# A change to a kernel

A Trainium2 kernel in raw Bass. Each change is traced through the code before it is run; then its result is given, and at the end why.

## The inputs

From the reference program:

~~~python
kernel_name = 'mk_macaron_d1_jaxref_r4_484ca6'
~~~

The reference program's inputs, by name, type and shape:

~~~text
L0_attn_x: float32 [32, 512, 256]
L0_attn_Wq: float32 [256, 256]
L0_attn_Wk: float32 [256, 256]
L0_attn_Wv: float32 [256, 256]
L0_attn_Wf: float32 [256, 256]
L0_attn_g_norm_w: float32 [64]
L0_attn_Wo: float32 [256, 256]
L0_ffn_m1: float32 [256, 64]
L0_ffn_m2: float32 [64, 16, 64]
L0_ffn_mb: float32 [16, 64]
L0_ffn_w1: float32 [256, 16, 64]
L0_ffn_w2: float32 [64, 16, 256]
L0_ffn_b2: float32 [256]
~~~

## The kernel

This version passes the check below. Parts that the changes do not touch are left out, as marked.

~~~python
from contextlib import ExitStack
import concourse.bass as bass
from concourse import mybir
P = 128
class Tile:
    def __init__(self, n0, base, tiles, i=None, unroll=2):
        self.n = n0 if i is None else i * unroll + n0
        self.row = self.n - base
        self.slot = n0 % 2
        self.half = n0 // 2 if i is None else i * (unroll // 2) + n0 // 2
        self.ring = n0 % 4
        self.chunk = (n0 - base) % 4
        self.seq = (n0 - base) // 4 if i is None else i * (unroll // 4) + (n0 - base) // 4
        self.last = base + tiles
    def has(self, lag):
        return not isinstance(self.n, int) or 0 <= self.n - lag < self.last
def after(eng, sem, tile, lag=0):
    if tile.has(lag):
        eng.wait_ge(sem, tile.n + (1 - lag))
def after_dma(eng, sems, tile, lag=0):
    if tile.has(lag):
        eng.wait_ge(sems[tile.slot], tile.half * 16 + 16 * (1 - lag // 2))
def after_ring_dma(eng, sems, tile, lag=0):
    if tile.has(lag):
        eng.wait_ge(sems[tile.ring], tile.seq * 16 + 16 * (1 - lag // 4))
def pipeline(eng, stages, tiles, base, unroll, longest_lag):
    stages = [(*entry, 0)[:3] for entry in stages]
    low = min(o for _, o, _ in stages)
    high = max(o for _, o, _ in stages)
    def step(s, i=None):
        for stage, offset, extra in stages:
            if i is not None or 0 <= s + offset < tiles + extra:
                stage(Tile(base + s + offset, base, tiles, i, unroll))
    start = -(-(longest_lag - low) // unroll) * unroll
    trips = max((tiles - high - start) // unroll, 0)
    for s in range(-high, start):
        step(s)
    if trips:
        with eng.Fori(0, trips) as i:
            for s in range(unroll):
                step(start + s, i)
    for s in range(start + trips * unroll, tiles - low):
        step(s)
def build(nc, a, out, tiles, d_model, d_ff, d2, d_low, heads):
    f32, f16, bf16 = mybir.dt.float32, mybir.dt.float16, mybir.dt.bfloat16
    ALU = mybir.AluOpType
    ACT = mybir.ActivationFunctionType
    AX = mybir.AxisListType
    KD = d_model // P
    KF = d_ff // P
    GROUPS = d_ff // d2
    BANK = 512
    EPS = 1e-5
    S_LOW = 64.0
    S_UP = 64.0
    S_DOWN = 16.0
    FFN_SCALE = 0.5 / (S_UP * S_DOWN)
    FLOOR = -3.0e38
    FAR_BELOW = -(2.0 ** 40)
    S_ATT = 64.0
    HD = d_model // heads
    PAIRS = d_model // P
    CHUNKS = 4
    GATE = 1.0 / 8.0
    QK_SCALE = float(HD) ** -0.5
    MIDDLE = P // 2
    ctx = ExitStack()
    with ctx:
# ... lines 69 to 74 left out
        def four(name):
            return [sem(f"{name}{r}") for r in range(4)]
        def psum(scope, name, cols, dt=f32):
            return scope.enter_context(nc.psum_tensor(name, [P, cols], dt))
        ident16 = sb("ident16", [P, P], f16)
        far_ident = sb("far_ident", [P, P], bf16)
        w1_hl = sb("w1_hl", [P, 2, KD, d_ff], f16)
        w2_hl = sb("w2_hl", [P, 2, KF, d_model], f16)
        m1_hl = sb("m1_hl", [P, 2, KD, P], f16)
        m2_high2 = sb("m2_high2", [P, d_ff], f16)
        m2_low_mb = sb("m2_low_mb", [P, d_ff], f16)
# ... lines 86 to 91 left out
        wqkfv_hl = sb("wqkfv_hl", [P, 2, KD, 4 * d_model], f16)
        wo_hl = sb("wo_hl", [P, 2, KD, d_model], f16)
        ramp16 = sb("ramp16", [P, P], f16)
        late16 = sb("late16", [P, P], f16)
        early16 = sb("early16", [P, P], f16)
# ... lines 97 to 106 left out
        xn_hl = sb("xn_hl", [P, 2, 2, d_model], f16)
        xT_hl = sb("xT_hl", [P, 4, 2, KD, P], f16)
        step = sb("step", [P, GROUPS, d2 + 2], bf16)
        low_h1 = sb("low_h1", [P, 2, P], f16)
# ... lines 111 to 119 left out
        with ExitStack() as staging:
            def st(name, shape, dt=f32):
                return staging.enter_context(nc.sbuf_tensor(name, shape, dt))
            w1_f = st("w1_f", [P, KD, d_ff])
            w2_f = st("w2_f", [P, KF, d_model])
            m1_f = st("m1_f", [P, KD, P])
# ... lines 126 to 128 left out
            mb_parts = st("mb_parts", [1, 3, d_ff], f16)
            b2_f = st("b2_f", [P, d_model])
            wqkfv_f = st("wqkfv_f", [P, KD, 4, d_model])
            wo_f = st("wo_f", [P, KD, d_model])
# ... lines 133 to 135 left out
            with nc.Block() as block:
# ... lines 137 to 165 left out
                def _(pool):
                    nc.gpsimd.memset(ident16[:, :], 0.0).then_inc(ident_zeroed, 1)
                    pool.wait_ge(ident_zeroed, 1)
                    nc.gpsimd.affine_select(out=ident16[:, :], in_=ident16[:, :], compare_op=ALU.not_equal,
# ... lines 170 to 210 left out
                def _(act):
                    nc.scalar.preload_act_table_set("natural_log_exp_and_others")
                    act.wait_ge(loaded["m1"], 32)
                    nc.scalar.activation(m1_hl[:, 0], m1_f[:, :, :], ACT.Copy, scale=S_LOW).then_inc(highs_made, 1)
                    act.wait_ge(loaded["m2"], 32)
                    nc.scalar.activation(m2_high2[:, :], m2_f[:, :], ACT.Copy, scale=S_LOW).then_inc(highs_made, 1)
                    act.wait_ge(loaded["w1"], 16)
                    nc.scalar.activation(w1_hl[:, 0], w1_f[:, :, :], ACT.Copy, scale=S_UP).then_inc(highs_made, 1)
                    act.wait_ge(loaded["w2"], 32)
                    nc.scalar.activation(w2_hl[:, 0], w2_f[:, :, :], ACT.Copy, scale=S_DOWN).then_inc(highs_made, 1)
                    act.wait_ge(loaded["b2"], 16)
                    nc.scalar.activation(half_b2[:, :], b2_f[:, :], ACT.Copy, scale=0.5).then_inc(highs_made, 1)
                    act.wait_ge(loaded["wqkfv"], 64)
                    nc.scalar.activation(wqkfv_hl[:, 0], wqkfv_f[:, :, :, :].rearrange("p k n d -> p k (n d)"),
                                         ACT.Copy, scale=S_ATT).then_inc(highs_made, 1)
                    act.wait_ge(wo_scaled, 1)
                    nc.scalar.activation(wo_hl[:, 0], wo_f[:, :, :], ACT.Copy, scale=S_ATT).then_inc(highs_made, 1)
# ... lines 228 to 266 left out
        class Norm:
# ... lines 268 to 282 left out
            def aggregate(self, dve, t):
                if isinstance(t.n, int):
# ... lines 285 to 296 left out
            def high(self, act, t):
# ... lines 298 to 300 left out
                nc.scalar.activation(xn_hl[:, t.slot, 0], xc[:, t.slot], ACT.Copy,
# ... lines 302 to 307 left out
            def transpose(self, pe, t, xT_ps):
                after(pe, self.low_made, t)
                after(pe, self.xT_made, t, lag=1)
                for part in range(2):
                    for k in range(KD):
                        at = (part * KD + k) * P
                        last = nc.tensor.transpose(xT_ps[:, at:at + P],
                                                   xn_hl[:, t.slot, part, k * P:(k + 1) * P], ident16[:, :])
                last.then_inc(self.xT_done, 1)
            def evacuate(self, act, t, xT_ps):
                after(act, self.xT_done, t)
                nc.scalar.activation(xT_hl[:, t.ring], xT_ps, ACT.Copy).then_inc(self.xT_made, 1)
        def three(dst, left, right, blocks):
            last = None
            for k in range(blocks):
                for lp, rp in ((0, 0), (0, 1), (1, 0)):
                    last = nc.tensor.matmul(dst, left(lp, k), right(rp, k), start=(k == 0 and lp == rp),
                                            stop=(k == blocks - 1 and lp == 1))
            return last
        def ffn_phase(src, dst, base):
# ... lines 328 to 337 left out
            xT_ps = front_ps[:, 0:BANK // 2].bitcast(f16)
            low_ps = front_ps[:, BANK // 2:BANK // 2 + P]
            PER_BANK = BANK // P
            low_hl = fb("low_hl", [P, 2, P], f16)
            runmax = fb("runmax", [P, d_ff])
            unpicked = fb("unpicked", [P, 2, d_ff], bf16)
            midT_hl = fb("midT_hl", [P, 2, 2, KF, P], f16)
            with nc.Block() as block:
                @block.sync
                def _(sp):
                    def load_residual(t):
                        after(sp, out_made, t, lag=2)
                        sp.dma_start(x_res[:, t.slot], src_t[t.row]).then_inc(res_loaded[t.slot], 16)
                    def store(t):
                        after(sp, out_made, t)
                        sp.dma_start(dst_t[t.row], x_out[:, t.slot]).then_inc(out_stored[t.slot], 16)
                    pipeline(sp, [(lambda t: norm.load(sp, t, src_t), 6), (load_residual, 0), (store, -2)],
# ... lines 355 to 358 left out
                def _(pool):
# ... lines 360 to 363 left out
                    pipeline(pool, [(lambda t: norm.centre(pool, t), 5), (add_bias, -1)],
                             tiles, base, UNROLL, LONGEST_LAG)
                @block.scalar
                def _(act):
# ... lines 368 to 372 left out
                    def low_high(t):
                        after(act, low_done, t)
                        after(act, logits_done, t, lag=2)
                        nc.scalar.activation(low_hl[:, t.slot], low_ps, ACT.Copy).then_inc(low_high_made, 1)
                        nc.scalar.activation(low_h1[0:d_low, t.slot], low_ps[0:d_low, :],
                                             ACT.Copy).then_inc(low_h1_made, 1)
# ... lines 379 to 381 left out
                    pipeline(act, [(lambda t: norm.high(act, t), 4), (low_high, 2), (mid_high, 0),
# ... lines 383 to 385 left out
                def _(dve):
# ... lines 387 to 419 left out
                    pipeline(dve, [(finish, -2), (lambda t: norm.stats(dve, t), 5),
# ... lines 421 to 425 left out
                def _(pe):
                    def mask_logits(t):
# ... lines 428 to 430 left out
                        for c in range(2):
# ... lines 432 to 434 left out
                            last = nc.tensor.matmul(logits_ps[:, cols], low_h1[:, t.slot], m2_low_mb[:, cols],
                                                    start=False, stop=True)
                        last.then_inc(logits_done, 1)
                    def up(t):
                        after(pe, mid_low_made, t, lag=2)
                        for c in range(KF):
                            cols = slice(c * P, (c + 1) * P)
                            for k in range(KD):
                                for wp, xp in ((0, 0), (0, 1), (1, 0)):
                                    nc.tensor.matmul(mid_ps[t.slot][:, cols], w1_hl[:, wp, k, cols],
                                                     xT_hl[:, t.ring, xp, k],
                                                     start=(c % PER_BANK == 0 and k == 0 and wp == xp),
                                                     stop=False, skip_group_check=True)
                    def pick(t):
                        after(pe, unpicked_made, t)
                        for c in range(KF):
                            cols = slice(c * P, (c + 1) * P)
                            last = nc.tensor.matmul(mid_ps[t.slot][:, cols], unpicked[:, t.slot, cols],
                                                    far_ident[:, :], start=False, stop=True,
                                                    skip_group_check=True)
                        last.then_inc(mid_picked, 1)
                    def low_rank(t):
# ... lines 457 to 459 left out
                        three(low_ps, lambda p, k: m1_hl[:, p, k], lambda p, k: xT_hl[:, t.ring, p, k],
                              KD).then_inc(low_done, 1)
# ... lines 462 to 471 left out
                    pipeline(pe, [(mask_logits, 1), (low_rank, 2), (up, 0), (pick, 0), (transpose_x, 3),
# ... lines 473 to 475 left out
        def project_phase(src, projected):
            src_t = src.rearrange("(t p) d -> t p d", p=P)
            base, UNROLL, LONGEST_LAG = 0, 4, 4
            D = d_model
# ... lines 480 to 483 left out
            xT_ps = [b[:, :].bitcast(f16)[:, 0:2 * D] for b in bank_xT]
            qkfv_out = scope.enter_context(nc.sbuf_tensor("qkfv_out", [P, 4, 4, D], f32))
# ... lines 486 to 488 left out
            qkfv_stored = four("qkfv_stored")
            with nc.Block() as block:
                @block.sync
                def _(sp):
                    def store(t):
                        after(sp, swish_made, t)
                        after(sp, fv_scaled, t)
                        sp.dma_start(projected[t.row], qkfv_out[:, t.ring]).then_inc(qkfv_stored[t.ring], 16)
                    pipeline(sp, [(lambda t: norm.load(sp, t, src_t), 6), (store, 0)],
# ... lines 498 to 501 left out
                def _(pool):
                    pipeline(pool, [(lambda t: norm.centre(pool, t), 5)], tiles, base, UNROLL, LONGEST_LAG)
                @block.vector
                def _(dve):
# ... lines 506 to 508 left out
                    pipeline(dve, [(lambda t: norm.stats(dve, t), 5), (low, 4),
# ... lines 510 to 512 left out
                def _(act):
# ... lines 514 to 517 left out
                    def swish(t):
                        after(act, qk_projected, t)
                        after_ring_dma(act, qkfv_stored, t, lag=4)
                        nc.scalar.activation(qkfv_out[:, t.ring, 0:2],
                                             bank_qk[t.slot][:, :].rearrange("p (n d) -> p n d", n=2),
                                             ACT.Silu, scale=1.0 / S_ATT).then_inc(swish_made, 1)
                    def scale_fv(t):
                        after(act, fv_projected, t)
                        nc.scalar.activation(qkfv_out[:, t.ring, 2:4],
                                             bank_fv[t.slot][:, :].rearrange("p (n d) -> p n d", n=2),
                                             ACT.Copy, scale=1.0 / S_ATT).then_inc(fv_scaled, 1)
                    pipeline(act, [(lambda t: norm.high(act, t), 4), (evacuate_xT, 2), (swish, 0), (scale_fv, 0)],
                             tiles, base, UNROLL, LONGEST_LAG)
                @block.tensor
                def _(pe):
                    def transpose_x(t):
                        norm.transpose(pe, t, xT_ps[t.slot])
                    def project_qk(t):
                        after(pe, norm.xT_made, t)
                        after(pe, swish_made, t, lag=2)
                        for a in range(PAIRS):
                            cols = slice(a * P, (a + 1) * P)
                            three(bank_qk[t.slot][:, cols], lambda p, k: wqkfv_hl[:, p, k, cols],
                                  lambda p, k: xT_hl[:, t.ring, p, k], KD)
                        three(bank_qk[t.slot][:, D:2 * D], lambda p, k: xT_hl[:, t.ring, p, k],
                              lambda p, k: wqkfv_hl[:, p, k, D:2 * D], KD).then_inc(qk_projected, 1)
                    def project_fv(t):
                        after(pe, fv_scaled, t, lag=2)
                        three(bank_fv[t.slot][:, :], lambda p, k: xT_hl[:, t.ring, p, k],
                              lambda p, k: wqkfv_hl[:, p, k, 2 * D:4 * D], KD).then_inc(fv_projected, 1)
                    pipeline(pe, [(project_qk, 0), (transpose_x, 3), (project_fv, 0)],
                             tiles, base, UNROLL, LONGEST_LAG)
            scope.close()
        def attention_phase(src, projected, dst):
            src_t = src.rearrange("(t p) d -> t p d", p=P)
            dst_t = dst.rearrange("(t p) d -> t p d", p=P)
            base, UNROLL, LONGEST_LAG = 0, 4, 6
            D = d_model
            scope = ExitStack()
            def fb(name, shape, dt=f32):
                return scope.enter_context(nc.sbuf_tensor(name, shape, dt))
            bank_logits = psum(scope, "bank_logits", BANK)
            bank_pair = psum(scope, "bank_pair", 2 * BANK)
            bank_T = psum(scope, "bank_T", BANK)
            bank_state = psum(scope, "bank_state", BANK)
            bank_G = psum(scope, "bank_G", BANK)
# ... lines 564 to 570 stand in the diff
            qkv = fb("qkv", [P, 4, 3, D])
            gate = fb("gate", [P, 4, D])
            absgate = fb("absgate", [P, 2, D])
            lnone = fb("lnone", [P, 2, D])
            logsig = fb("logsig", [P, 2, D])
            gate_hl = fb("gate_hl", [P, 4, 2, D], f16)
            keep = fb("keep", [P, 4, D])
            expG = fb("expG", [P, 4, D])
            expnG = fb("expnG", [P, 2, D])
            decay_rows = fb("decay_rows", [P, 4, D])
            decay_own = fb("decay_own", [P, 4, D])
            decay_col = fb("decay_col", [P, 4, PAIRS])
            St = fb("St", [P, 4, D])
            kT_StT = fb("kT_StT", [P, 4, 2, PAIRS, P])
            PtT = fb("PtT", [P, 2, PAIRS, P])
            masked = fb("masked", [P, 2, 2, 2, PAIRS * P])
            logit = fb("logit", [P, 2, D])
            minus_top = fb("minus_top", [P, 2, heads])
            prob = fb("prob", [P, 2, D])
            total = fb("total", [P, 2, heads])
            inv_total = fb("inv_total", [P, 2, heads])
            Pt = fb("Pt", [P, 2, D])
            state = fb("state", [P, 2, 2, PAIRS, P])
            state_sum = fb("state_sum", [P, 2, PAIRS, P])
            o_raw = fb("o_raw", [P, 2, D])
            o_sq = fb("o_sq", [P, 2, D])
            o_sum = fb("o_sum", [P, 2, heads])
            o_sum_eps = fb("o_sum_eps", [P, 2, heads])
            o_rms = fb("o_rms", [P, 2, heads])
            o_norm = fb("o_norm", [P, 2, D])
            o_hl = fb("o_hl", [P, 2, 2, D], f16)
# ... lines 602 to 607 stand in the diff
                "decay_col_done", "decay_col_made", "St_made", "T_done", "T_made",
                "A_done", "B_done", "AB_masked", "L_done", "logit_made", "minus_top_made", "prob_made",
# ... lines 610 to 616 stand in the diff
            def pairs_of(ap):
                return ap.rearrange("p (a c) -> p a c", a=PAIRS)
            def per_head(ap):
                return ap.rearrange("p (h a) -> p h a", a=1).broadcast_to([P, heads, HD])
            LATER = range(1, CHUNKS)
            EARLIER = range(0, CHUNKS - 1)
            def after_chunk(eng, sem, t, counted, lag=0):
                chunk = (t.chunk - lag) % CHUNKS
                if chunk in counted and t.has(lag):
                    seq = t.seq + (t.chunk - lag) // CHUNKS
                    eng.wait_ge(sem, seq * len(counted) + chunk - counted[0] + 1)
            def after_last_chunk(eng, sem, t, counted, lag):
                if (t.chunk - lag) % CHUNKS not in counted:
                    lag += 1
                after_chunk(eng, sem, t, counted, lag)
            with nc.Block() as block:
                @block.sync
                def _(sp):
                    def load_gate(t):
                        after(sp, S["gate_logsig"], t, lag=4)
                        sp.dma_start(gate[:, t.ring], projected[t.row, :, 3]).then_inc(gate_loaded[t.ring], 16)
                    def load_qkv(t):
                        after(sp, S["o_done"], t, lag=4)
                        sp.dma_start(qkv[:, t.ring], projected[t.row, :, 0:3]).then_inc(qkv_loaded[t.ring], 16)
                    def load_residual(t):
                        after(sp, S["att_res_added"], t, lag=2)
                        sp.dma_start(x_res[:, t.slot], src_t[t.row]).then_inc(res_loaded[t.slot], 16)
# ... lines 644 to 650 stand in the diff
                @block.gpsimd
                def _(pool):
                    def gate_low(t):
                        after(pool, S["gate_high"], t)
                        nc.gpsimd.tensor_tensor(gate_hl[:, t.ring, 1], logsig[:, t.slot], gate_hl[:, t.ring, 0],
                                                ALU.subtract).then_inc(S["gate_low"], 1)
                    def own_decay(t):
                        if t.chunk:
                            after_chunk(pool, S["decay_rows_made"], t, LATER)
                            after_chunk(pool, S["Hk_made"], t, LATER, lag=4)
                            nc.gpsimd.tensor_tensor(
                                pairs_of(decay_own[:, t.ring]), pairs_of(decay_rows[:, t.ring]),
                                own_head[:, :].rearrange("p (a c) -> p a c", a=1).broadcast_to([P, PAIRS, P]),
                                ALU.mult).then_inc(S["decay_own_made"], 1)
                    def weight(t):
                        after(pool, S["prob_made"], t)
                        after(pool, S["PtT_done"], t, lag=2)
                        nc.gpsimd.tensor_tensor(Pt[:, t.slot], prob[:, t.slot], expG[:, t.ring],
                                                ALU.mult).then_inc(S["Pt_made"], 1)
                    def rms(t):
                        after(pool, S["o_sum_made"], t)
                        nc.gpsimd.tensor_tensor(o_sum_eps[:, t.slot], o_sum[:, t.slot],
                                                eps_sum_col[:, :].broadcast_to([P, heads]),
                                                ALU.add).then_inc(S["o_sum_eps_made"], 1)
                        after(pool, S["o_sum_eps_made"], t)
                        nc.gpsimd.tensor_tensor(o_rms[:, t.slot], o_sum_eps[:, t.slot],
                                                minus_half[:, :].broadcast_to([P, heads]),
                                                ALU.pow).then_inc(S["o_rms_made"], 1)
                        after(pool, S["o_rms_made"], t)
                        after(pool, S["o_low_made"], t, lag=2)
                        nc.gpsimd.tensor_tensor(heads_of(o_norm[:, t.slot]), heads_of(o_raw[:, t.slot]),
                                                per_head(o_rms[:, t.slot]), ALU.mult).then_inc(S["o_norm_made"], 1)
                    pipeline(pool, [(rms, -2), (weight, 0), (gate_low, 4), (own_decay, 2)],
                             tiles, base, UNROLL, LONGEST_LAG)
                @block.scalar
                def _(act):
                    nc.scalar.preload_act_table_set("natural_log_exp_and_others")
                    def gate_abs(t):
                        after_ring_dma(act, gate_loaded, t)
                        nc.scalar.activation(absgate[:, t.slot], gate[:, t.ring], ACT.Abs
                                             ).then_inc(S["gate_abs"], 1)
                    def gate_softplus(t):
# ... lines 693 to 699 left out
                    def gate_high(t):
# ... lines 701 to 703 left out
                        nc.scalar.activation(gate_hl[:, t.ring, 0], logsig[:, t.slot], ACT.Copy
                                             ).then_inc(S["gate_high"], 1)
                        after(act, S["St_made"], t, lag=4)
                        nc.scalar.activation(keep[:, t.ring], logsig[:, t.slot], ACT.Exp, scale=GATE
                                             ).then_inc(S["keep_made"], 1)
                    def exp_sums(t):
                        after(act, S["G_done"], t)
                        after(act, S["St_made"], t, lag=2)
                        nc.scalar.activation(expnG[:, t.slot], G_ps, ACT.Exp, scale=-1.0
                                             ).then_inc(S["expnG_made"], 1)
                        after(act, S["Pt_made"], t, lag=4)
                        nc.scalar.activation(expG[:, t.ring], G_ps, ACT.Exp).then_inc(S["expG_made"], 1)
                        if t.chunk:
                            after_chunk(act, S["decay_own_made"], t, LATER, lag=4)
                            nc.scalar.activation(decay_rows[:, t.ring], decay_ps, ACT.Exp
                                                 ).then_inc(S["decay_rows_made"], 1)
                            after_chunk(act, S["decay_col_done"], t, LATER)
                            after_chunk(act, S["Hv_made"], t, LATER, lag=4)
                            nc.scalar.activation(decay_col[:, t.ring], col_ps, ACT.Exp
                                                 ).then_inc(S["decay_col_made"], 1)
                    def evacuate_T(t):
                        after(act, S["T_done"], t)
                        after(act, S["B_done"], t, lag=4)
                        nc.scalar.activation(kT_StT[:, t.ring],
                                             bank_T[:, :].rearrange("p (n a t) -> p n a t", n=2, a=PAIRS),
                                             ACT.Copy).then_inc(S["T_made"], 1)
                    def softmax_exp(t):
                        after(act, S["minus_top_made"], t)
                        after(act, S["Pt_made"], t, lag=2)
                        after(act, S["inv_total_made"], t, lag=2)
                        for h in range(heads):
                            cols = slice(h * HD, (h + 1) * HD)
                            last = nc.scalar.activation(prob[:, t.slot, cols], logit[:, t.slot, cols], ACT.Exp,
                                                        bias=minus_top[:, t.slot, h:h + 1],
                                                        accum_out=total[:, t.slot, h:h + 1])
                        last.then_inc(S["prob_made"], 1)
                    def evacuate_PtT(t):
                        after(act, S["PtT_done"], t)
                        after(act, S["o_done"], t, lag=2)
                        nc.scalar.activation(PtT[:, t.slot], pairs_of(PtT_ps), ACT.Copy).then_inc(S["PtT_made"], 1)
                    def square(t):
                        after(act, S["o_raw_made"], t)
                        after(act, S["o_sum_made"], t, lag=2)
                        nc.scalar.activation(o_sq[:, t.slot], o_raw[:, t.slot], ACT.Square
# ... lines 748 to 762 stand in the diff
                def _(dve):
                    def gate_logsig(t):
                        after(dve, S["gate_ln"], t)
                        after(dve, S["gate_low"], t, lag=2)
                        after(dve, S["keep_made"], t, lag=2)
                        nc.vector.scalar_tensor_tensor(logsig[:, t.slot], gate[:, t.ring], 0.0, lnone[:, t.slot],
                                                       ALU.min, ALU.subtract).then_inc(S["gate_logsig"], 1)
                    def make_St(t):
                        after(dve, S["expnG_made"], t)
                        after(dve, S["keep_made"], t)
                        after(dve, S["o_done"], t, lag=4)
                        nc.vector.scalar_tensor_tensor(St[:, t.ring], keep[:, t.ring], 1.0, expnG[:, t.slot],
                                                       ALU.subtract, ALU.mult, reverse0=True
                                                       ).then_inc(S["St_made"], 1)
                    def mask_AB(t):
                        has_A, has_B = t.has(0), t.has(2)
                        which = slice(0 if has_A else 1, 2 if has_B else 1)
                        count = which.stop - which.start
                        after(dve, S["A_done"], t)
                        after(dve, S["B_done"], t, lag=2)
                        after(dve, S["L_done"], t, lag=2)
                        after(dve, S["o_done"], t, lag=4)
                        nc.vector.tensor_tensor(
                            masked[:, t.slot, :, which].rearrange("p z b (a t) -> p z (b a) t", a=PAIRS),
                            pair_ps[:, :, which].rearrange("p z b (a t) -> p z (b a) t", a=PAIRS),
                            causal[:, :].rearrange("p (z b t) -> p z b t", z=1, b=1
                                                   ).broadcast_to([P, 2, count * PAIRS, P]),
                            ALU.mult).then_inc(S["AB_masked"], 1)
                    def scale_logits(t):
                        after(dve, S["L_done"], t)
                        after(dve, S["expG_made"], t)
                        after(dve, S["prob_made"], t, lag=2)
                        nc.vector.scalar_tensor_tensor(logit[:, t.slot], L_ps, QK_SCALE,
                                                       expG[:, t.ring], ALU.mult, ALU.mult
                                                       ).then_inc(S["logit_made"], 1)
                        after(dve, S["logit_made"], t)
                        nc.vector.tensor_reduce(minus_top[:, t.slot], heads_of(logit[:, t.slot]), AX.X, ALU.max,
                                                negate=True).then_inc(S["minus_top_made"], 1)
# ... lines 801 to 816 left out
                    def decay_Hk(t):
                        if t.chunk:
# ... lines 819 to 821 left out
                            nc.vector.tensor_tensor(state[:, t.slot, 0], state_sum[:, 0],
                                                    pairs_of(decay_own[:, t.ring]), ALU.mult
                                                    ).then_inc(S["Hk_made"], 1)
                    def decay_Hv(t):
                        if t.chunk:
# ... lines 827 to 829 left out
                            for a in range(PAIRS):
                                last = nc.vector.scalar_tensor_tensor(
                                    state[:, t.slot, 1, a], state_sum[:, 1, a], decay_col[:, t.ring, a:a + 1],
                                    own_head[:, :], ALU.mult, ALU.mult)
                            last.then_inc(S["Hv_made"], 1)
                    def divide_o(t):
                        after(dve, S["o_done"], t)
                        after(dve, S["inv_total_made"], t)
                        after(dve, S["o_norm_made"], t, lag=2)
                        nc.vector.tensor_tensor(heads_of(o_raw[:, t.slot]), heads_of(o_ps),
                                                per_head(inv_total[:, t.slot]), ALU.mult
                                                ).then_inc(S["o_raw_made"], 1)
# ... lines 842 to 845 left out
                    def o_low(t):
                        after(dve, S["o_high_made"], t)
                        nc.vector.tensor_tensor(o_hl[:, t.slot, 1], o_norm[:, t.slot], o_hl[:, t.slot, 0],
                                                ALU.subtract).then_inc(S["o_low_made"], 1)
                    def finish(t):
                        after(dve, S["proj_done"], t)
                        after_dma(dve, res_loaded, t)
                        after_dma(dve, out_stored, t, lag=2)
                        nc.vector.scalar_tensor_tensor(x_out[:, t.slot], out_ps, HD ** 0.5 / S_ATT,
                                                       x_res[:, t.slot], ALU.mult, ALU.add
                                                       ).then_inc(S["att_res_added"], 1)
                    pipeline(dve, [(divide_o, -2), (decay_Hv, 0), (sum_squares, -2), (scale_logits, 0),
# ... lines 858 to 861 left out
                def _(pe):
                    def transpose_kSt(t):
                        after_ring_dma(pe, qkv_loaded, t)
                        after(pe, S["St_made"], t)
                        after(pe, S["T_made"], t, lag=1)
                        for n, rows in enumerate((qkv[:, t.ring, 1], St[:, t.ring])):
                            for a in range(PAIRS):
                                at = (n * PAIRS + a) * P
                                last = nc.tensor.transpose(bank_T[:, at:at + P], rows[:, a * P:(a + 1) * P],
                                                           ident32[:, :])
                        last.then_inc(S["T_done"], 1)
                    def head_products(which, left, right, done):
                        for z in range(2):
                            rows = slice(z * HD, (z + 1) * HD)
                            for a in range(PAIRS):
                                last = nc.tensor.matmul(pair_ps[:, z, which, a * P:(a + 1) * P],
                                                        left(rows, a), right(rows, a), start=True, stop=True)
                        last.then_inc(done, 1)
                    def products_A(t):
                        after(pe, S["T_made"], t)
                        after(pe, S["AB_masked"], t, lag=1)
                        qT = pairs_of(qkv[:, t.ring, 0])
                        head_products(0, lambda r, a: kT_StT[r, t.ring, 0, a], lambda r, a: qT[r, a], S["A_done"])
                    def products_B(t):
                        after(pe, S["PtT_made"], t)
                        pe.wait_ge(S["AB_masked"], t.n + 2)
                        head_products(1, lambda r, a: kT_StT[r, t.ring, 1, a], lambda r, a: PtT[r, t.slot, a],
                                      S["B_done"])
                    def with_state(t, dst, left, which, made, inner, right, done):
                        after_chunk(pe, made, t, LATER)
                        for a in range(PAIRS):
                            if t.chunk:
                                nc.tensor.matmul(dst[:, a * P:(a + 1) * P], left[:, a],
                                                 state[:, t.slot, which, a], start=True, stop=True)
                            for z in range(2):
                                at = a * P + z * HD
                                last = nc.tensor.matmul(dst[:, at:at + HD], inner[:, z, a * P:(a + 1) * P],
                                                        right[:, at:at + HD], start=(t.chunk == 0),
                                                        stop=True,
                                                        skip_group_check=True)
                        last.then_inc(done, 1)
                    def logits(t):
                        after(pe, S["AB_masked"], t)
                        after_last_chunk(pe, S["decay_col_made"], t, LATER, lag=-1)
                        after(pe, S["logit_made"], t, lag=1)
                        with_state(t, L_ps, pairs_of(qkv[:, t.ring, 0]), 0, S["Hk_made"], masked[:, t.slot, :, 0],
                                   St[:, t.ring], S["L_done"])
# ... lines 909 to 915 stand in the diff
                        if t.chunk < CHUNKS - 1:
                            after_last_chunk(pe, S["state_sum_made"], t, EARLIER, lag=1)
                            k, v = qkv[:, t.ring, 1], qkv[:, t.ring, 2]
                            for n, (left, right) in enumerate(((k, St[:, t.ring]), (St[:, t.ring], v))):
                                for a in range(PAIRS):
                                    cols = slice(a * P, (a + 1) * P)
                                    at = (n * PAIRS + a) * P
                                    last = nc.tensor.matmul(bank_state[:, at:at + P], left[:, cols], right[:, cols],
                                                            start=True, stop=True)
                            last.then_inc(S["update_done"], 1)
                    def log_gate_sums(t):
                        after(pe, S["gate_low"], t)
                        after(pe, S["expG_made"], t, lag=1)
                        after_last_chunk(pe, S["decay_rows_made"], t, LATER, lag=1)
                        now = gate_hl[:, t.ring]
                        past = gate_hl[:, (t.ring - 1) % 4]
                        for part in range(2):
                            last = nc.tensor.matmul(G_ps, ramp16[:, :], now[:, part],
                                                    start=(part == 0), stop=(part == 1))
                        if t.chunk:
                            terms = [(late16, past), (early16, now)]
                            for n, (ones, gates) in enumerate(terms):
                                for part in range(2):
                                    last = nc.tensor.matmul(decay_ps, ones[:, :], gates[:, part],
                                                            start=(n == 0 and part == 0), stop=(n == 1 and part == 1))
                        last.then_inc(S["G_done"], 1)
                        if t.chunk:
                            after(pe, S["logit_made"], t, lag=2)
                            after_last_chunk(pe, S["decay_col_made"], t, LATER, lag=1)
                            for a in range(PAIRS):
                                for n, (ones, gates) in enumerate(terms):
                                    for part in range(2):
                                        last = nc.tensor.matmul(col_ps[:, a:a + 1],
                                                                gates[:, part, a * P:(a + 1) * P], ones[:, 0:1],
# ... lines 950 to 967 stand in the diff
                              KD).then_inc(S["proj_done"], 1)
                    def transpose_Pt(t):
                        after(pe, S["Pt_made"], t)
                        after(pe, S["att_res_added"], t, lag=4)
                        for a in range(PAIRS):
# ... lines 973 to 979 stand in the diff
            scope.close()
        norm = Norm("ffn")
        res_loaded, out_stored = pair("res_loaded"), pair("out_stored")
        low_done, low_high_made = sem("low_done"), sem("low_high_made")
        low_h1_made, low_low_made = sem("low_h1_made"), sem("low_low_made")
        logits_done, runmax_made, step_made = sem("logits_done"), sem("runmax_made"), sem("step_made")
        unpicked_made, mid_picked = sem("unpicked_made"), sem("mid_picked")
        mid_high_made, mid_low_made = sem("mid_high_made"), sem("mid_low_made")
        res_done, res_biased, out_made = sem("res_done"), sem("res_biased"), sem("out_made")
        x1 = nc.dram_tensor("x1", [tiles * P, d_model], f32, kind="Internal").ap()
        x2 = nc.dram_tensor("x2", [tiles * P, d_model], f32, kind="Internal").ap()
        ffn_phase(a["x"], x1, 0)
        projected = nc.dram_tensor("projected", [tiles, P, 4, d_model], f32, kind="Internal").ap()
        project_phase(x1, projected)
        attention_phase(x1, projected, x2)
        ffn_phase(x2, out, tiles)
INPUTS = {
    "x": "L0_attn_x", "Wq": "L0_attn_Wq", "Wk": "L0_attn_Wk", "Wv": "L0_attn_Wv", "Wf": "L0_attn_Wf",
    "g": "L0_attn_g_norm_w", "Wo": "L0_attn_Wo", "m1": "L0_ffn_m1", "m2": "L0_ffn_m2", "mb": "L0_ffn_mb",
    "w1": "L0_ffn_w1", "w2": "L0_ffn_w2", "b2": "L0_ffn_b2",
}
def kernel(**inputs):
    import numpy as _np
    import concourse.bacc as _bacc
    from concourse import mybir as _mybir
    from concourse.bass_utils import run_bass_kernel_spmd as _run
    nc = _bacc.Bacc("TRN2", target_bir_lowering=False, num_devices=1)
    arrays, a = {}, {}
    for short, name in INPUTS.items():
        arr = _np.ascontiguousarray(inputs[name])
        if short == "x":
            shape = arr.shape
            arr = arr.reshape(-1, shape[-1])
        arrays[f"in_{name}"] = arr
        a[short] = nc.dram_tensor(f"in_{name}", arr.shape, _mybir.dt.from_np(arr.dtype), kind="ExternalInput").ap()
    tokens, d_model = arrays["in_L0_attn_x"].shape
    d_low, groups, d2 = arrays["in_L0_ffn_m2"].shape
    heads = d_model // arrays["in_L0_attn_g_norm_w"].shape[0]
    out = nc.dram_tensor("out", (tokens, d_model), _mybir.dt.float32, kind="ExternalOutput").ap()
# ... lines 1019 to 1021 left out
~~~

## The check

Each version is built for the chip and then run in the instruction-level simulator with its race detector on. The run must end, and the outputs must be finite and agree with the reference within bounds. A version can fail by a data race, a semaphore race, a deadlock, NaN or inf, wrong values, a read of memory that it has not written, or a refusal by the build. The simulator fills memory that was never written with NaN and refuses most reads of bytes that still belong to an earlier tile.

## Change 1, to the kernel above

~~~diff
--- before.py
+++ after.py
@@ -564,7 +564,7 @@
             bank_o = psum(scope, "bank_o", BANK)
             bank_ends = psum(scope, "bank_ends", BANK)
             L_ps, col_ps = bank_logits[:, 0:D], bank_logits[:, D:D + PAIRS]
-            o_ps, oT_ps = bank_o[:, 0:D], bank_o[:, D:2 * D].bitcast(f16)
+            o_ps = bank_o[:, 0:D]
             out_ps, PtT_ps = bank_ends[:, 0:D], bank_ends[:, D:2 * D]
             G_ps, decay_ps = bank_G[:, 0:D], bank_G[:, D:2 * D]
             pair_ps = bank_pair[:, :].rearrange("p (z b c) -> p z b c", z=2, b=2)
@@ -602,6 +602,7 @@
             oT = fb("oT", [P, 2, 2, KD, P], f16)
             gate_loaded, qkv_loaded = four("gate_loaded"), four("qkv_loaded")
             res_loaded, out_stored = pair("att_res_loaded"), pair("att_out_stored")
+            oT_turned = four("oT_turned")
             S = {n: sem(n) for n in (
                 "gate_abs", "gate_exp", "gate_ln", "gate_logsig", "gate_high", "gate_low", "keep_made",
                 "G_done", "expG_made", "expnG_made", "decay_rows_made", "decay_own_made",
@@ -610,7 +611,7 @@
                 "inv_total_made", "Pt_made", "PtT_done", "PtT_made",
                 "update_done", "state_sum_made", "Hk_made", "Hv_made",
                 "o_done", "o_raw_made", "o_sq_made", "o_sum_made", "o_sum_eps_made", "o_rms_made",
-                "o_norm_made", "o_high_made", "o_low_made", "oT_done", "oT_made",
+                "o_norm_made", "o_high_made", "o_low_made",
                 "proj_done", "att_res_added")}
             def heads_of(ap):
                 return ap.rearrange("p (h m) -> p h m", h=heads)
@@ -644,7 +645,15 @@
                     def store(t):
                         after(sp, S["att_res_added"], t)
                         sp.dma_start(dst_t[t.row], x_out[:, t.slot]).then_inc(out_stored[t.slot], 16)
-                    pipeline(sp, [(load_residual, -3), (load_qkv, 2), (load_gate, 6), (store, -4)],
+                    def turn_o(t):
+                        if isinstance(t.n, int) and t.n < 4:
+                            sp.wait_ge(S["o_low_made"], t.n + 1)
+                        elif isinstance(t.n, int):
+                            sp.wait_ge(S["att_res_added"], t.n - 1)
+                        sp.dma_start_transpose(oT[:, t.slot].rearrange("p n k t -> p (n k) t"),
+                                               o_hl[:, t.slot].rearrange("p n d -> p (n d)")
+                                               ).then_inc(oT_turned[t.ring], 16)
+                    pipeline(sp, [(load_residual, -3), (load_qkv, 2), (load_gate, 6), (store, -4), (turn_o, -2)],
                              tiles, base, UNROLL, LONGEST_LAG)
                     for s in range(2):
                         sp.wait_ge(out_stored[s], 16 * tiles // 2)
@@ -748,15 +757,11 @@
                                              ).then_inc(S["o_sq_made"], 1)
                     def o_high(t):
                         after(act, S["o_norm_made"], t)
-                        after(act, S["oT_done"], t, lag=2)
+                        after_ring_dma(act, oT_turned, t, lag=2)
                         nc.scalar.activation(o_hl[:, t.slot, 0], o_norm[:, t.slot], ACT.Copy
                                              ).then_inc(S["o_high_made"], 1)
-                    def evacuate_oT(t):
-                        after(act, S["oT_done"], t)
-                        after(act, S["proj_done"], t, lag=2)
-                        nc.scalar.activation(oT[:, t.slot], oT_ps, ACT.Copy).then_inc(S["oT_made"], 1)
                     pipeline(act, [(evacuate_PtT, -1), (evacuate_T, 1), (square, -2), (gate_abs, 4),
-                                   (gate_softplus, 4), (softmax_exp, 0), (o_high, -2), (evacuate_oT, -3),
+                                   (gate_softplus, 4), (softmax_exp, 0), (o_high, -2),
                                    (gate_high, 4), (exp_sums, 2)],
                              tiles, base, UNROLL, LONGEST_LAG)
                 @block.vector
@@ -909,7 +914,6 @@
                     def read_out(t):
                         pe.wait_ge(S["AB_masked"], t.n + 3)
                         after(pe, S["o_raw_made"], t, lag=1)
-                        after(pe, S["oT_made"], t, lag=2)
                         with_state(t, o_ps, PtT[:, t.slot], 1, S["Hv_made"], masked[:, t.slot, :, 1],
                                    qkv[:, t.ring, 2], S["o_done"])
                     def update_states(t):
@@ -950,18 +954,8 @@
                                                                 start=(n == 0 and part == 0),
                                                                 stop=(n == 1 and part == 1))
                             last.then_inc(S["decay_col_done"], 1)
-                    def transpose_o(t):
-                        after(pe, S["o_low_made"], t)
-                        after(pe, S["oT_made"], t, lag=1)
-                        after(pe, S["o_raw_made"], t, lag=-1)
-                        for part in range(2):
-                            for k in range(KD):
-                                at = (part * KD + k) * P
-                                last = nc.tensor.transpose(oT_ps[:, at:at + P], o_hl[:, t.slot, part, k * P:(k + 1) * P],
-                                                           ident16[:, :])
-                        last.then_inc(S["oT_done"], 1)
                     def project_out(t):
-                        after(pe, S["oT_made"], t)
+                        after_ring_dma(pe, oT_turned, t)
                         after(pe, S["PtT_made"], t, lag=-3)
                         after(pe, S["att_res_added"], t, lag=1)
                         three(out_ps, lambda p, k: oT[:, t.slot, p, k], lambda p, k: wo_hl[:, p, k],
@@ -973,7 +967,7 @@
                             last = nc.tensor.transpose(PtT_ps[:, a * P:(a + 1) * P], Pt[:, t.slot, a * P:(a + 1) * P],
                                                        ident32[:, :])
                         last.then_inc(S["PtT_done"], 1)
-                    pipeline(pe, [(transpose_kSt, 1), (logits, 0), (transpose_o, -3), (products_A, 1),
+                    pipeline(pe, [(transpose_kSt, 1), (logits, 0), (products_A, 1),
                                   (products_B, -1), (update_states, 0), (log_gate_sums, 2), (project_out, -4),
                                   (read_out, -1), (transpose_Pt, 0)],
                              tiles, base, UNROLL, LONGEST_LAG)
~~~

### Trace

**Step 1. The diff, hunk by hunk.**
1. `oT_ps`, the f16 view of `bank_o[:, D:2 * D]`, goes; `o_ps` stays.
2. `oT_turned = four(...)` adds four semaphores, indexed by ring.
3. `oT_done` and `oT_made` leave `S`.
4. The sync queue gains `turn_o` at offset -2, listed last: a DMA transpose from `o_hl[:, t.slot]` to `oT[:, t.slot]`, +16 on `oT_turned[t.ring]`.
5. `o_high` now waits with `after_ring_dma(act, oT_turned, t, lag=2)`; `evacuate_oT` goes.
6. `read_out` loses its wait on `oT_made` lag 2.
7. `transpose_o` goes; `project_out` waits on `oT_turned`.
8. The PE stage list drops `transpose_o`.

**Step 2. `oT_ps` and the removed names.** `oT_ps` was used by `transpose_o` and `evacuate_oT`, both removed. `oT_done` and `oT_made` were waited on in those two, in `o_high`, `read_out` and `project_out`; each printed wait is replaced or removed. No printed reader of either name remains.

**Step 3. Legality of the transpose.** `bank_fv[t.slot][:, :]` receives `wqkfv_hl[:, p, k, 2 * D:4 * D]`. If that bank is 512 columns, as `BANK` suggests, D is 256 and KD is 2. The source is then [128, 512] f16 and the destination [128, 4, 128] f16, both in SBUF. The Trainium skill's DMA page asks for HWDGE, 2-byte elements, an SBUF destination, a partition count that is a multiple of 16 and 32-byte alignment. SP is HWDGE, f16 is 2 bytes, and 128 partitions fits. Slot strides are 1024 bytes a partition. Block b of the output should hold column block b of the input turned, in the (n k) order that `project_out` reads as `oT[:, t.slot, p, k]`. Only SP issues transposes in the printed lines, so no second transposing stream appears. Nothing printed shows a refusal.

**Step 4. Which trips are static.** Attention has base 0, UNROLL 4, LONGEST_LAG 6. On sync, low is -4, so `start = -(-(6 + 4) // 4) * 4 = 12`. Tile 2 of `turn_o` runs at s = 4, which is static. On scalar the lowest printed offset is -2, so start is 8, and `o_high` of tile 2 at s = 4 is static as well. Both see integers.

**Step 5. `project_out`'s new wait.** With lag 0, tile n waits for `oT_turned[n % 4] >= 16 * (n // 4) + 16`. Tile 0 needs 16 on ring 0; tile 5 needs 32 on ring 1. These are exactly that tile's own transpose. The count is right.

**Step 6. `o_high`'s new wait. Does lag 2 name tile n-2?** The helper reads `eng.wait_ge(sems[tile.ring], tile.seq * 16 + 16 * (1 - lag // 4))`. The ring is the tile's own ring, and `2 // 4` is 0. So the wait is `oT_turned[n % 4] >= 16 * (n // 4 + 1)`, which is the completion of `turn_o` for tile n itself.
- Tile 0: `has(2)` tests 0 <= -2, false; no wait.
- Tile 1: 0 <= -1, false; no wait.
- Tile 2: 0 <= 0, true; ring 2, seq 0, so `oT_turned[2] >= 16`.

The one other use with a lag, lag 4 in `swish`, gives `1 - 1` and is correct; this is the only printed ring wait with a lag that is not a multiple of 4.

**Step 7. Who can raise `oT_turned[2]`?** Only `turn_o` for tiles 2, 6, 10 and so on. For tile 2, `t.n < 4` holds, so sync runs `sp.wait_ge(S["o_low_made"], 3)` first. Tile 6 sits later on the same sync queue, behind that wait. `o_low_made` gains its third count from `o_low(2)`, which opens with `after(dve, S["o_high_made"], t)`, that is `o_high_made >= 3`. The third count of `o_high_made` comes from `o_high(2)`, which is the instruction behind the wait on `oT_turned[2]`.

The circle is: `o_high(2)` on scalar, `turn_o(2)` on sync, `o_low(2)` on vector, `o_high(2)`. No other printed line increments any of the three.

**Step 8. Could something release it?** Tiles 0 and 1 give `o_low_made` = 2, one short of 3. `turn_o(0)` and `turn_o(1)` raise rings 0 and 1, not ring 2. The semaphores come from `four`, the same helper that serves the loads, whose first wait also starts from 16 after one DMA. The circle stays closed on every schedule, provided there are at least three tiles.

**Step 9. `turn_o` for later tiles.** For n >= 4 and static, the wait is `att_res_added >= n - 1`; inside `Fori` `t.n` is not an int and there is no wait at all. Sync's neighbours in step s give `o_done >= s - 1` from `load_qkv` and `att_res_added >= s - 3` from `store`. Neither shows that `o_low` of tile s-2 has finished. The transpose of tile 4 or later would therefore read `o_hl` unordered with its writers, a data race. It stands behind `turn_o(2)` on the sync queue, so it never issues at run time.

**Step 10. Tiles 0 and 1, for a race before the hang.** `turn_o(0)` reads `o_hl` slot 0 after `o_low_made >= 1`, which follows `o_high(0)`. `o_high(2)`, the next writer of slot 0, is blocked. `project_out(0)` reads `oT` after 16. These accesses are ordered.

**Step 11. The removed wait in `read_out`.** `oT_made` lag 2 kept PE's `bank_o` writes away from scalar's read of `oT_ps`. Nothing reads that half now, and `o_raw_made` lag 1 still guards `o_ps`.

**Step 12. Weighing.** Two faults were found. The self-wait in `o_high(2)` is certain and met early in attention, on scalar, sync and vector together. The unguarded reads by later `turn_o` tiles would be a race but lie beyond the block. The forecast is that the run stalls for ever at tile 2 of the attention phase.

Verdict before the run: it deadlocks (chance of passing: 3 in 100).

### Result

The version deadlocked.

~~~text
DeadlockException: Deadlock detected!
simulate(): machine quiescent with 13 timeline(s) still parked — deadlock:
  Core 0: ACT waits for SP, SP waits for DVE, DVE waits for ACT.
  The program has branches, so an instruction said to be still to come may never run.
  Core 0: ACT is stuck at I-6097 (Activation, kernel.py:761): oT_turned2 (Sem182) is 0 and must be >= 16. SP I-5323 (DmaTransposeAnt, kernel.py:653) would add 16, but comes 1 instruction after I-5321, where SP is stuck; 5 more instructions would add to it.
  Core 0: SP is stuck at I-5321 (DMACopy, kernel.py:647): att_res_added (Sem226) is 0 and must be >= 1. DVE I-6752 (TensorScalarPtr, kernel.py:859) would add 1, but comes 3 instructions after I-6747, where DVE is stuck; 19 more instructions would add to it.
  Core 0: DVE is stuck at I-6747 (TensorTensor, kernel.py:853): o_high_made (Sem223) is 2 and must
~~~

## Trying a fix

Steps 6 and 7 found it: ACT wants oT_turned2 at 16, DVE has o_high_made at 2. SP is parked one stage earlier, in store(0), since finish(0) follows o_low(2). The DVE line is cut. Repair the helper's ring and count; supply step 9's missing o_low_made wait.

~~~diff
--- before.py
+++ after.py
@@ -23,5 +23,5 @@
 def after_ring_dma(eng, sems, tile, lag=0):
     if tile.has(lag):
-        eng.wait_ge(sems[tile.ring], tile.seq * 16 + 16 * (1 - lag // 4))
+        eng.wait_ge(sems[(tile.ring - lag) % 4], tile.seq * 16 + 16 * (1 + (tile.chunk - lag) // 4))
 def pipeline(eng, stages, tiles, base, unroll, longest_lag):
     stages = [(*entry, 0)[:3] for entry in stages]
@@ -647,8 +647,6 @@
                         sp.dma_start(dst_t[t.row], x_out[:, t.slot]).then_inc(out_stored[t.slot], 16)
                     def turn_o(t):
-                        if isinstance(t.n, int) and t.n < 4:
-                            sp.wait_ge(S["o_low_made"], t.n + 1)
-                        elif isinstance(t.n, int):
-                            sp.wait_ge(S["att_res_added"], t.n - 1)
+                        after(sp, S["o_low_made"], t)
+                        after(sp, S["att_res_added"], t, lag=2)
                         sp.dma_start_transpose(oT[:, t.slot].rearrange("p n k t -> p (n k) t"),
                                                o_hl[:, t.slot].rearrange("p n d -> p (n d)")
~~~

For tile 2 the helper now names ring 0 and 16; for tile 4, ring 2 and 16; lags 0 and 4 keep their old values. Each turn_o follows o_low of its tile and finish of tile n - 2, so o_hl and oT are ordered, also inside Fori. These waits point only to the same or earlier steps. What remains untested is the block order that the DMA transpose writes, and ordering that the removed PE stage may have supplied unseen. Chance of passing: 80 in 100.

The patched version passed the check.

The run confirms that the patched version ends without a race, a deadlock or wrong values; it was not run on a chip. The patch cures the fault and keeps the DMA transpose. Its `turn_o` waits were not run alone. Step 9's "missing o_low_made wait" is no second fault: `store` two tiles back already waits for `finish`, behind `o_low`. By the arithmetic of `after_dma`, two semaphores from `pair`, indexed by slot, would also name tile n - 2 at lag 2; that was not run.

## Why change 1 failed

The rule comes from the code: with four rings and one semaphore each, a lag that is not a multiple of four must move the ring, and the round as well where it crosses one. The kernel before the change waited on `oT_done` with lag 2, a single counter, where subtracting the lag is right; `transpose_o` waited there for `o_low_made` of its own tile. A chip would hang too: no increment can arrive.

The trace in hindsight. Step 6 decided it: tile 2 waits for its own transpose, and step 7 closes the circle. Step 7's link through `sp.wait_ge(S["o_low_made"], 3)` is a real dependency, but the run parked SP earlier, at `store(0)`.

Step 9 is false at "Neither shows that `o_low` of tile s-2 has finished". In step s, `store` of tile s-4 waits for `att_res_added` >= s-3, hence `finish(s-4)`. The message puts `finish(0)` 3 instructions after `o_low(2)` on DVE, so that wait follows `o_low(s-2)` in queue order, also inside `Fori`. The DVE stage order is left out, so the step rested on unseen lines. Step 12 carries the same error where it says the later `turn_o` reads "would be a race". The patched version states the `o_low_made` wait for every tile, and repeats the wait of `store`, so its pass does not test step 9.

To carry over. When a wait moves from one running counter to semaphores kept per ring, evaluate the helper for the exact lag and check that both the ring and the count name the earlier tile, not the tile itself.
